# A change to a kernel

A Trainium2 kernel in raw Bass. Each change is traced through the code before it is run; then its result is given, and at the end why.

## The inputs

The reference program's inputs, by name, type and shape:

~~~text
L0_attn_hidden_states: float32 [8, 256, 256]
L0_attn_Wq: float32 [2048, 256]
L0_attn_Wk: float32 [2048, 256]
L0_attn_Wv: float32 [4096, 256]
L0_attn_Wo: float32 [256, 4096]
L0_attn_Wq_conv: float32 [2048, 128, 4]
L0_attn_bq_conv: float32 [2048]
L0_attn_Wk_conv: float32 [2048, 128, 4]
L0_attn_bk_conv: float32 [2048]
L0_attn_Wg: float32 [16, 256]
L0_attn_bg: float32 [16]
L0_attn_Wb: float32 [16, 256]
L0_attn_bb: float32 [16]
L0_ffn_gate_w: float32 [256, 7]
L0_ffn_expert_bias: float32 [7]
L0_ffn_shared_w1: float32 [1, 256, 256]
L0_ffn_shared_w2: float32 [1, 128, 256]
L0_ffn_routed_w1: float32 [7, 256, 256]
L0_ffn_routed_w2: float32 [7, 128, 256]
L1_attn_w_qkv: float32 [768, 256]
L1_attn_w_swiglu: float32 [2048, 256]
L1_attn_w_out: float32 [256, 1024]
L1_ffn_gate_w: float32 [8, 256]
L1_ffn_w1: float32 [8, 176, 256]
L1_ffn_w2: float32 [8, 176, 256]
L1_ffn_w3: float32 [8, 256, 176]
L1_ffn_sw1: float32 [352, 256]
L1_ffn_sw2: float32 [352, 256]
L1_ffn_sw3: float32 [256, 352]
L2_attn_wq: float32 [256, 256]
L2_attn_bq: float32 [256]
L2_attn_wk: float32 [256, 256]
L2_attn_bk: float32 [256]
L2_attn_wv: float32 [256, 256]
L2_attn_bv: float32 [256]
L2_attn_wo: float32 [256, 256]
L2_attn_bo: float32 [256]
L2_ffn_Wsh_up: float32 [2, 256, 128]
L2_ffn_Wsh_down: float32 [2, 128, 256]
L2_ffn_Wrt_up: float32 [16, 256, 128]
L2_ffn_Wrt_down: float32 [16, 128, 256]
L2_ffn_W_router: float32 [256, 16]
L3_attn_Wq: float32 [16, 256]
L3_attn_Wk: float32 [16, 256]
L3_attn_Wog: float32 [256, 256]
L3_attn_Wig: float32 [256, 256]
L3_attn_g_weight: float32 [256]
L3_ffn_W_router: float32 [8, 256]
L3_ffn_W_sgate: float32 [1, 256]
L3_ffn_Ws_gate_up: float32 [256, 1408]
L3_ffn_Ws_down: float32 [704, 256]
L3_ffn_We_gate_up: float32 [8, 256, 352]
L3_ffn_We_down: float32 [8, 176, 256]
~~~

## The kernel

This version passes the check below. Parts that the changes do not touch are left out, as marked.

~~~python
import concourse.bass as bass
from concourse import mybir
from contextlib import ExitStack
F32 = mybir.dt.float32
F32R = mybir.dt.float32r
BF16 = mybir.dt.bfloat16
I32 = mybir.dt.int32
F16 = mybir.dt.float16
ACT = mybir.ActivationFunctionType
ALU = mybir.AluOpType
AX = mybir.AxisListType
P = 128
# ... lines 13 to 16 left out
W = 512
# ... lines 18 to 29 left out
PIECES = 4
# ... lines 31 to 35 left out
PAIR_COL = HEAD_COLS
# ... lines 37 to 55 left out
class Layer:
    def __init__(self, J, act, scale):
        self.J, self.act, self.scale = J, act, scale
        self.cols = 2 * KC * P + D
class Sparse:
    def __init__(self, E, F, J, pre, act, gated, router):
        self.E, self.F, self.J, self.pre, self.act, self.gated, self.router = E, F, J, pre, act, gated, router
        self.ups = 2 if gated else 1
        self.cols = self.ups * KC * P + D
        self.HC = 2 if F > P else 1
        self.hid = F // self.HC
        self.piece = 608 if gated else 512
        self.per = 2 if gated else 1
        self.ecols = self.piece * self.per
        self.base = J * self.cols
        self.width = self.base + E * self.ecols
        self.pieces = J + E * self.per
        self.blocks = (2 * T + E * (P - 1)) // P
        self.steps = NW * J
        self.early = pre * J
        self.late = self.steps - self.early
        self.slots = self.paced()
    def added_in(self, w):
        return max(0, (w + 1) * self.J - self.early)
    def front_of(self, g):
        return max(self.slot_of(GROUP * g + GROUP - 1), self.late + g)
    def slot_of(self, t):
        return self.slots[t]
    def paced(self):
        slots, k = [], 2
        for t in range(NT):
            added = self.added_in(t // (W // P))
            k = max(k, added + 1 if added else 0)
            if slots.count(k) == (1 + k % 2 if k < self.late else 2):
                k += 1
            slots.append(k)
        return slots
class Stage:
    def __init__(self, kind, name, before, tailed):
        self.kind, self.name = kind, name
        self.f = FFNS[name] if kind == 'ffn' else None
        self.m = MOES[name] if kind == 'moe' else None
        self.tailed, self.next = tailed, None
        self.routed = kind == 'moe' or name == 'L0'
        self.router = self.m.router if self.m else 0
        (self.pieces, self.steps, self.ln, self.tr, self.l0, self.moe, self.rt, self.added, self.blocks, self.xd, self.gates) = before
FFNS = {
    'L0': Layer(J=L0_E + 1, act=ACT.Silu, scale=0.5),
    'AFT': Layer(J=L1_DFF // P, act=ACT.Silu, scale=1.0),
}
MOES = {
    'L1': Sparse(E=L1_E, F=L1_I, J=3, pre=2, act=ACT.Silu, gated=True, router=1),
    'L2': Sparse(E=L2_E, F=L2_F, J=L2_SH, pre=3, act=ACT.Gelu, gated=False, router=2),
    'L3': Sparse(E=L3_E, F=L3_I, J=6, pre=2, act=ACT.Silu, gated=True, router=3),
}
FFNW = max(_f.J * _f.cols for _f in FFNS.values())
EXPERTS = NW * L0_E
EARLY_UPS = 2 * len(SHIFTS) + NW
RAW_SLOTS, RAW_COLS = 4, 768
MOEW = max(_m.width for _m in MOES.values())
MAXB = max(_m.blocks for _m in MOES.values())
NBP = 48
# ... lines 118 to 123 stand in the diff
def build(nc, d, out):
    with ExitStack() as ctx:
        def size_of(shape, dt):
            n = 2 if dt in (BF16, F16) else 4
            for s in shape[1:]:
                n *= s
            return -(-n // 64) * 64
        class Region:
            def __init__(self, lo, hi):
                self.hi, self.at = hi, lo
            def put(self, name, shape, dt=F32):
                t = nc.alloc_sbuf_tensor_at(name, shape, dt, offset=self.at)
                self.at += size_of(shape, dt)
                assert self.at <= self.hi, (name, self.at - self.hi)
                return t
        main = Region(-(-nc.sbuf_base // 64) * 64, nc.sbuf_usable_end)
        X = main.put('X', [P, NT, D])
        XTH = main.put('XTH', [P, KC, T], F32R)
        xtl = main.at
        XTL = main.put('XTL', [P, KC, T], F32R)
        RAW = main.put('RAW', [P, RAW_SLOTS, RAW_COLS])
        IDZ = main.put('IDZ', [P, S])
        TAB = main.put('TAB', [P, 2, P])
        ID, BLK, ONE = TAB[:, 0, :], TAB[0:112, 1, 0:112], TAB[0:112, 1, 112:113]
        ONE16 = main.put('ONE16', [P, 16])
        CSH = main.put('CSH', [112, len(SHIFTS)], I32)
        RWS = main.put('RWS', [P, 4, KC, 64], F32R)
        HALVES = main.put('HALVES', [32, 16])
        SEVEN = main.put('SEVEN', [P, 2 * NT], I32)
        SIZES = main.put('SIZES', [P, 8])
        EB = main.put('EB', [P, 8])
        ORD = main.put('ORD', [P, 16])
        ST6 = main.put('ST6', [P, NT, 6])
        MV = main.put('MV', [P, NT, 2])
        VE = main.put('VE', [P, 2 * NT])
        SD = main.put('SD', [P, 2 * NT])
        NB = main.put('NB', [P, NT])
        RS = main.put('RS', [P, 2 * NT])
        TRB = main.put('TRB', [P, 2, P], BF16)
        IOH = main.put('IOH', [P, P], F16)
        IDH = main.put('IDH', [P, NT], F16)
        M128 = main.put('M128', [P, NT])
        RST = main.put('RST', [P, 16, NT])
        W12 = main.put('W12', [P, 2, NT])
        SGT = main.put('SGT', [P, NT])
        POSI = main.put('POSI', [P, 2 * NT], I32)
        IDX = main.put('IDX', [P, NBP], I32)
        EBI = main.put('EBI', [1, NBP], I32)
        xn0 = main.at
        XN = main.put('XN', [P, NT, D])
        a0, a1 = main.at, nc.sbuf_usable_end
        r = Region(a0, a1)
        WH = r.put('WH', [P, FFNW], F32R)
        WL = r.put('WL', [P, FFNW], F32R)
        HID = r.put('HID', [P, L0_E, T])
        sc0 = r.at
# ... lines 180 to 207 left out
        SGS = r.put('SGS', [P, 2, W])
        SHH = r.put('SHH', [P, 2, W], F32R)
        SHL = r.put('SHL', [P, 2, W], F32R)
# ... lines 211 to 255 left out
        HWH = r.put('HWH', [P, 2, ALL_COLS], F32R)
        HWL = r.put('HWL', [P, 2, ALL_COLS], F32R)
# ... lines 258 to 368 left out
        hh_done, h_ready, down_done = sem('hh_done'), sem('h_ready'), sem('down_done')
# ... lines 370 to 397 left out
        pieces = steps = ln = tr = l0 = moe = rt = added = blocks = xd = gates = 0
        for s in STAGES:
            kind, _, name = s.partition(':')
            tailed = len(stages) and stages[-1].kind == 'moe' and kind in ('moe', 'attn1', 'attn2')
            st = Stage(kind, name, (pieces, steps, ln, tr, l0, moe, rt, added, blocks, xd, gates), tailed)
            if tailed:
                stages[-1].next = st
            if kind == 'ffn':
                pieces += st.f.J
                steps += NW * st.f.J
# ... lines 408 to 410 left out
            if kind == 'moe':
                pieces += st.m.pieces
                steps += st.m.steps
                gates += st.m.steps * st.m.gated
# ... lines 415 to 422 left out
            if kind == 'attn0':
                pieces += (HK + 1) * PIECES
                xd += HK * NW
            if kind == 'attn1':
                pieces += KC
                tr += 1
            if kind == 'attn2':
                pieces += 4
                xd += B
            if kind == 'attn3':
                pieces += 10
# ... lines 434 to 442 left out
        def f32(ap):
            return ap.bitcast(F32)
# ... lines 445 to 449 left out
        def xt(k, lo, n):
            return XTH[:, k, bass.ds(lo, n)], XTL[:, k, bass.ds(lo, n)]
# ... lines 452 to 456 left out
        def rows_of(st, t):
            return XNR[:, t % GROUP, :] if st.tailed else XN[:, t, :]
        def banks_of(st):
            return TURN_BANKS if st.routed else RING
        def tables_vector(dve):
# ... lines 462 to 477 left out
            nc.vector.tensor_tensor(RWS[:, :, :, 16:32], RWR[:, :, :, :], f32(RWS[:, :, :, 0:16]), ALU.subtract).then_inc(consts, 1)
        def twice(a):
            return a[:, :].rearrange('p (m t) -> p m t', m=2)
        def front_moments(dve, st, g):
            tiles, part = tiles_of(g)
            if st.tailed:
# ... lines 484 to 511 left out
        def front_norm(act, st, g):
            act.wait_ge(ln_rs, GROUPS * st.ln + g + 1)
            if st.tailed and g:
# ... lines 515 to 520 left out
        def front_store(act, st, g):
            act.wait_ge(xn_ready, st.ln * NT + GROUP * (g + 1))
            rows = XNR[:, :, :] if st.tailed else XN[:, tiles_of(g)[1], :]
            nc.scalar.dma_start(dxn[g * W:(g + 1) * W, :].rearrange('(t p) d -> p t d', p=P), rows).then_inc(xn_out, 16)
        def front_turn(pe, st, p):
# ... lines 526 to 529 left out
            turn_pair(bank[banks[p % len(banks)]], XNR if st.tailed else XN, p, GROUP if st.tailed else NT)
# ... lines 531 to 593 left out
        def pair_low(dve, o, n, p):
            dve.wait_ge(xt_hi, n * HALF + p + 1)
            part = slice(p * 2 * P, (p + 1) * 2 * P)
            nc.vector.tensor_tensor(XTL[:, :, part], o[:, :].rearrange('p (k t) -> p k t', k=KC), f32(XTH[:, :, part]),
                                    ALU.subtract).then_inc(xt_lo, 1)
# ... lines 599 to 610 left out
        def best_two(lo, hi, E):
            n = hi - lo
            le, rk, cb = LE[:, lo:hi, 0:E], RK[:, lo:hi, 0:E], CB[:, lo:hi, 0:E]
            most = SM[:, 2, lo:hi]
# ... lines 615 to 655 left out
        def route0_vector(dve, st):
# ... lines 657 to 663 left out
            step(nc.vector.tensor_scalar(rk, rk, 1.0, None, ALU.subtract))
# ... lines 665 to 677 left out
        def search0_least(dve, st, n):
            dve.wait_ge(nflags, len(SHIFTS) * st.l0 + n + 1)
            step(nc.vector.tensor_scalar(NF[:, :], bank[4][0:112, 0:1], 1.0, 1.0, ALU.max, ALU.subtract))
# ... lines 681 to 691 left out
        def keep0_weights(dve, st, product):
# ... lines 693 to 700 left out
            step(nc.vector.tensor_tensor(flat(KEPT), flat(KEPT), total(1), ALU.subtract))
# ... lines 702 to 710 left out
        def up_tensor(pe, st, j, a, tok):
            ff = st.f
            pe.wait_ge(w_ready, st.pieces + j + 1)
            for m in range(2):
                for k in range(KC):
                    col = j * ff.cols + (m * KC + k) * P
                    last = mm3(bank[2 * m + a][:, :], (WH[:, col:col + P], WL[:, col:col + P]), xt(k, tok, W), k == 0, k == KC - 1)
            return last
        def down_tensor(st, j, a, first, final, low=6):
            col = j * st.f.cols + st.f.cols - D
# ... lines 721 to 726 left out
        def round_tensor(pe, st, i):
            ff = st.f
            before = at(nc.tensor, i, ff.J, st.steps)
            for j in range(ff.J):
                up_tensor(pe, st, j, j % 2, at(nc.tensor, i, W, 0)).then_inc(up_done, 1)
                if j:
                    pe.wait_ge(h_ready, before + j)
# ... lines 734 to 736 left out
        def last_down(pe, st, count):
            pe.wait_ge(h_ready, count)
            down_tensor(st, st.f.J - 1, (st.f.J - 1) % 2, False, True)
        def round_scalar(act, st, i):
            ff = st.f
            before = at(nc.scalar, i, ff.J, st.steps)
            for j in range(ff.J):
# ... lines 744 to 748 left out
                nc.scalar.activation(HH[:, j % 2, :], HF[:, j % 2, :], ACT.Copy).then_inc(hh_done, 1)
        def round_vector(dve, st, i):
            ff = st.f
            before = at(nc.vector, i, ff.J, st.steps)
            for j in range(ff.J):
# ... lines 754 to 761 left out
                dve.wait_ge(hh_done, before + (j + 1))
                nc.vector.tensor_tensor(HL[:, LOW_SLOT[a], :], HF[:, a, :], f32(HH[:, a, :]), ALU.subtract).then_inc(h_ready, 1)
        def add_result(st, tile, low=6):
# ... lines 765 to 773 left out
        def aft_tensor(pe, st):
            pe.wait_ge(xt_lo, st.tr * HALF)
            rounds(pe, round_tensor, st)
            last_down(pe, st, st.steps + NW * st.f.J)
        def aft_vector(dve, st):
            rounds(dve, round_vector, st)
            dve.wait_ge(down_done, st.steps + NW * st.f.J)
# ... lines 781 to 785 left out
        def l0_tensor(pe, st):
            front_tensor(pe, st)
            def up(s):
                w, j = (s, 0) if s < NW else expert_of(s - NW)
                if s >= 2:
                    pe.wait_ge(h_done, st.steps + s - 1)
                up_tensor(pe, st, j, s % 2, w * W).then_inc(up_done, 1)
            def shared_out(w):
                pe.wait_ge(h_ready, st.steps + w + 1)
# ... lines 795 to 797 left out
            def down(i):
# ... lines 799 to 805 left out
                pe.wait_ge(h_ready, st.steps + NW + i + 1)
# ... lines 807 to 828 left out
        def l0_scalar(act, st):
            front_scalar(act, st)
            route0_scalar(act, st)
            def silu(s):
                act.wait_ge(up_done, st.steps + s + 1)
                nc.scalar.activation(GS[:, s % 2, :], bank[s % 2][:, :], ACT.Silu).then_inc(act_done, 1)
            def shared_high(w):
                if w >= 2:
                    act.wait_ge(down_done, st.steps + w - 1)
                act.wait_ge(h_done, st.steps + w + 1)
                nc.scalar.activation(HH[:, w % 2, :], HF[:, w % 2, :], ACT.Copy).then_inc(hh_done, 1)
            def high(i):
                w, j = expert_of(i)
                act.wait_ge(down_done, st.steps + NW + max(i - 2, 0))
                act.wait_ge(h_done, st.steps + NW + i + 1)
                nc.scalar.activation(HH[:, i % 3, :], HID[:, j - 1, w * W:(w + 1) * W], ACT.Copy).then_inc(hh_done, 1)
# ... lines 845 to 867 left out
        def l0_pool(pool, st):
            for i in range(EXPERTS):
                w, j = expert_of(i)
                pool.wait_ge(h_ready, st.steps + NW + i)
                pool.wait_ge(down_done, st.steps + NW + max(i - 2, 0))
                pool.wait_ge(hh_done, st.steps + NW + i + 1)
                nc.gpsimd.tensor_tensor(HL[:, LOW_SLOT[i % 3], :], HID[:, j - 1, w * W:(w + 1) * W], f32(HH[:, i % 3, :]),
                                        ALU.subtract).then_inc(h_ready, 1)
        def l0_vector(dve, st):
            front_vector(dve, st)
            route0_vector(dve, st)
            def product(s):
                w, j = (s, 0) if s < NW else expert_of(s - NW)
                o = HID[:, j - 1, w * W:(w + 1) * W] if j else HF[:, s % 2, :]
                dve.wait_ge(act_done, st.steps + s + 1)
                nc.vector.tensor_tensor(o, GS[:, s % 2, :], bank[2 + s % 2][:, :], ALU.mult).then_inc(h_done, 1)
            def shared_low(w):
                if w >= 2:
                    dve.wait_ge(down_done, st.steps + w - 1)
                dve.wait_ge(hh_done, st.steps + w + 1)
                nc.vector.tensor_tensor(HL[:, LOW_SLOT[w % 2], :], HF[:, w % 2, :], f32(HH[:, w % 2, :]), ALU.subtract).then_inc(h_ready, 1)
            def shared_in(w):
                dve.wait_ge(down_done, st.steps + w + 1)
                add_result(st, w * (W // P)).then_inc(shared_done, 1)
            def added(i):
                w, j = expert_of(i)
                dve.wait_ge(down_done, st.steps + NW + i + 1)
# ... lines 895 to 905 left out
            shared_low(0)
            scores0_kept(dve, st, 1, 1)
            shared_low(1)
            for n in range(SEARCH):
# ... lines 910 to 916 left out
                if 1 <= n < 3:
                    shared_low(n + 1)
# ... lines 919 to 959 left out
        def shared_up(pe, st, s):
            m = st.m
            w, j = divmod(s, m.J)
            if w == 0:
                pe.wait_ge(w_ready, st.pieces + j + 1)
            for u in range(m.ups):
                for k in range(KC):
                    col = j * m.cols + (u * KC + k) * P
# ... lines 968 to 970 left out
        def shared_down(pe, st, s):
            m = st.m
            w, j = divmod(s, m.J)
            col = j * m.cols + m.cols - D
            pe.wait_ge(h_ready, st.steps + s + 1)
            if j == 0 and st.added + w:
                pe.wait_ge(shared_added, st.added + w)
            for u in range(W // P):
                hid = slice(u * P, (u + 1) * P)
                last = mm3(bank[6 + u // 2][:, (u % 2) * D:(u % 2 + 1) * D],
                           (SHH[:, s % 2, hid], SHL[:, s % 2, hid]), (MWH[:, col:col + D], MWL[:, col:col + D]),
# ... lines 982 to 996 left out
        def moe_tensor(pe, st):
            m = st.m
            F2 = m.ups * m.F
            if not st.tailed:
                front_tensor(pe, st)
            for s in range(m.early):
# ... lines 1003 to 1013 left out
            if m.early == 6:
                moe_inverse(pe, st, 2)
            shared_down(pe, st, m.early - 1)
            if m.early == 6:
# ... lines 1018 to 1059 left out
            pe.wait_ge(w_ready, st.pieces + m.pieces)
            cols = []
            for b in range(m.blocks + 3 * LAGS):
                if b < m.blocks:
                    if b % CHUNK == 0:
                        cols += expert_columns(m, b)
                    turn(b)
                if LAGS <= b < m.blocks + LAGS:
                    up(b - LAGS, cols[b - LAGS])
                if 2 * LAGS <= b < m.blocks + 2 * LAGS:
                    turn_hidden(b - 2 * LAGS)
                if 3 * LAGS <= b:
                    down(b - 3 * LAGS, cols[b - 3 * LAGS])
            nx = st.next
            for k in range(m.front_of(GROUPS - 1) + (5 if nx else 1)):
# ... lines 1075 to 1086 left out
                if k < m.late:
                    shared_up(pe, st, m.early + k)
                if 1 <= k <= m.late:
                    shared_down(pe, st, m.early + k - 1)
# ... lines 1091 to 1096 left out
        def shared_scalar(act, st, s):
            a = s % 2
            act.wait_ge(up_done, st.steps + s + 1)
            nc.scalar.activation(SGS[:, a, :], bank[a][:, :], st.m.act).then_inc(act_done, 1)
            if st.m.gated:
                act.wait_ge(h_done, st.gates + s + 1)
            else:
                act.wait_ge(act_done, st.steps + s + 1)
            nc.scalar.activation(SHH[:, a, :], SGS[:, a, :], ACT.Copy).then_inc(hh_done, 1)
        def piece_of(m, j):
            return (j * m.cols, m.cols) if j < m.J else (m.base + (j - m.J) * m.piece, m.piece)
        def pieces_by(m, s):
            return m.pieces if s == m.early else max(min(m.J, 4), -(-m.pieces * s // m.early))
        def pieces_high(act, st, lo, hi):
            for j in range(lo, hi):
                n = st.pieces + j
                at_, cols = piece_of(st.m, j)
                act.wait_ge(raw_in[n % RAW_SLOTS], 16 * (n // RAW_SLOTS + 1))
                nc.scalar.activation(MWH[:, at_:at_ + cols], RAW[:, n % RAW_SLOTS, 0:cols], ACT.Copy).then_inc(w_hi, 1)
        def moe_scalar(act, st):
            m = st.m
            if not st.tailed:
                front_scalar(act, st)
            if st.tailed:
# ... lines 1121 to 1128 left out
            for s in range(m.early):
                shared_scalar(act, st, s)
                if st.tailed:
                    pieces_high(act, st, pieces_by(m, s), pieces_by(m, s + 1))
# ... lines 1133 to 1158 left out
            for k in range(m.front_of(GROUPS - 1) + (4 if nx else 1)):
                if k < m.late:
                    shared_scalar(act, st, m.early + k)
# ... lines 1162 to 1187 left out
        def moe_shift(dve, st):
# ... lines 1189 to 1192 left out
            nc.vector.tensor_tensor(ML1[:, :, 0:E], lg, MS[:, 0, :].unsqueeze(2).to_broadcast([P, NT, E]), ALU.subtract).then_inc(routed, 1)
# ... lines 1194 to 1196 left out
            dve.wait_ge(r_exp, st.moe + 1)
            step(nc.vector.tensor_reduce(MS[:, 1, :], me, AX.X, ALU.add))
            step(nc.vector.reciprocal(MS[:, 1, :], MS[:, 1, :]))
            step(nc.vector.scalar_tensor_tensor(me, me, 0.5, MS[:, 1, :].unsqueeze(2).to_broadcast([P, NT, E]), ALU.mult, ALU.mult))
            moe_best(st, 0)
        def moe_second(dve, st):
            E = st.m.E
            step(nc.vector.scalar_tensor_tensor(MT[:, :, 0:E], MM[:, 0, :, 0:E], -4.0, ME[:, :, 0:E], ALU.mult, ALU.add))
            moe_best(st, 1)
            nc.vector.tensor_tensor(MB[:, 0:E, :].rearrange('p e t -> p t e'), MM[:, 0, :, 0:E], MM[:, 1, :, 0:E], ALU.add).then_inc(routed, 1)
        def moe_places(dve, st):
            E = st.m.E
            flat = lambda t: t[:, 0:E, :].rearrange('p e t -> p (e t)')
            before, totals = slots_of(st, 0, E), slots_of(st, 1, E)
            dve.wait_ge(r_prefix, st.moe + 1)
            step(nc.vector.tensor_tensor_scan(flat(SCN), flat(RST), bank[COUNT][:, 256:256 + E * NT], 0.0, ALU.mult, ALU.add))
            some = PRD[:, 0, 0:E, :]
            step(nc.vector.tensor_tensor(some, SCN[:, 0:E, NT - 1:NT].to_broadcast([P, E, NT]),
                                         M128[:, :].unsqueeze(1).to_broadcast([P, E, NT]), ALU.is_gt))
            step(nc.vector.tensor_reduce(NBL[:, 0:E], some, AX.X, ALU.add))
            step(nc.vector.tensor_tensor_scan(CBE[:, 0:E], ONE16[:, 0:E], NBL[:, 0:E], 0.0, ALU.mult, ALU.add))
            step(nc.vector.tensor_tensor(EBE[:, 0:E], CBE[:, 0:E], NBL[:, 0:E], ALU.subtract))
            step(nc.vector.tensor_tensor(SCN[:, 0:E, :], SCN[:, 0:E, :], totals, ALU.subtract))
            step(nc.vector.tensor_tensor(SCN[:, 0:E, :], SCN[:, 0:E, :], before, ALU.add))
            step(nc.vector.scalar_tensor_tensor(SCN[:, 0:E, :], EBE[:, 0:E].unsqueeze(2).to_broadcast([P, E, NT]), float(P),
                                                SCN[:, 0:E, :], ALU.mult, ALU.add))
        def moe_slots(dve, st):
            E = st.m.E
            step(nc.vector.tensor_tensor(PRD[:, :, :, 0:E], MM[:, :, :, 0:E],
                                         SCN[:, 0:E, :].rearrange('p e t -> p t e').unsqueeze(1).to_broadcast([P, 2, NT, E]), ALU.mult))
            step(nc.vector.tensor_reduce(POS[:, :].rearrange('p (c t) -> p c t', c=2), PRD[:, :, :, 0:E], AX.X, ALU.add))
            step(nc.vector.tensor_copy(POSI[:, :], POS[:, :]))
            step(nc.vector.tensor_tensor(PBI[:, :], POSI[:, :], SEVEN[:, :], ALU.logical_shift_right))
            nc.vector.tensor_tensor(BLH[:, :], PBI[:, :], ONE16[:, 0:1].to_broadcast([P, 2 * NT]), ALU.mult)
            step(nc.vector.scalar_tensor_tensor(LOH[:, :], PBI[:, :], -float(P), POS[:, :], ALU.mult, ALU.add))
        def moe_hot(dve, st, c):
            chunks = 2 * NT // CHUNK
            cols = slice(c * CHUNK, (c + 1) * CHUNK)
            tiles = slice(c * CHUNK % NT, c * CHUNK % NT + CHUNK)
            if c >= 2:
                dve.wait_ge(r_hot_read, chunks * st.moe + c - 1)
            step(nc.vector.tensor_tensor(HOT[:, :, :], BLH[:, cols].unsqueeze(2).to_broadcast([P, CHUNK, NBP]),
                                         IOH[:, 0:NBP].unsqueeze(1).to_broadcast([P, CHUNK, NBP]), ALU.is_equal))
            step(nc.vector.tensor_tensor(AHOT[:, c % 2, :, :], HOT[:, :, :],
                                         IDH[:, tiles].unsqueeze(2).to_broadcast([P, CHUNK, NBP]), ALU.mult))
            nc.vector.tensor_tensor(BHOT[:, c % 2, :, :], LOH[:, cols].unsqueeze(2).to_broadcast([P, CHUNK, P]),
                                    IOH[:, :].unsqueeze(1).to_broadcast([P, CHUNK, P]), ALU.is_equal).then_inc(r_hot, 1)
        def moe_experts(dve, st):
            m = st.m
            ebc = EBC[:, :, 0:m.E]
            step(nc.vector.tensor_tensor(ebc, IOH[0:1, 0:NBP].unsqueeze(2).to_broadcast([1, NBP, m.E]),
                                         CBE[0:1, 0:m.E].unsqueeze(1).to_broadcast([1, NBP, m.E]), ALU.is_ge))
            step(nc.vector.tensor_reduce(EBF[:, :], ebc, AX.X, ALU.add))
            ecols, base = (SIZES[0:1, 2 * m.router + i:2 * m.router + i + 1].to_broadcast([1, NBP]) for i in range(2))
            step(nc.vector.scalar_tensor_tensor(EBF[:, :], EBF[:, :], float(m.E - 1), ecols, ALU.min, ALU.mult))
            nc.vector.tensor_tensor(EBI[:, :], EBF[:, :], base, ALU.add).then_inc(routed, 1)
# ... lines 1253 to 1270 stand in the diff
                o = bank[6 + q][:, :].rearrange('p (t d) -> p t d', t=2)
                tile = w * (W // P) + 2 * q
                if st.name == 'L3':
                    for t in range(2):
                        x = X[:, tile + t, :]
                        last = nc.vector.scalar_tensor_tensor(x, o[:, t, :], SGT[:, tile + t:tile + t + 1], x, ALU.mult, ALU.add)
                else:
                    x = X[:, tile:tile + 2, :]
                    last = nc.vector.scalar_tensor_tensor(x, o, 0.5, x, ALU.mult, ALU.add)
            last.then_inc(shared_added, 1)
        def combine(dve, st, t, c):
            n = NT * st.moe + t
            x = X[:, t, :]
            weighted = YG[:, (2 * n + c) % YGS, :]
            if c == 0:
                if t % (W // P) == 0:
                    dve.wait_ge(shared_added, st.added + t // (W // P) + 1)
                dve.wait_ge(y_in[n % (YGS // 2)], 32 * (n // (YGS // 2) + 1))
                nc.vector.scalar_tensor_tensor(x, weighted, W12[:, 0, t:t + 1], x, ALU.mult, ALU.add).then_inc(half_added, 1)
            else:
                dve.wait_ge(half_added, n + 1)
                nc.vector.scalar_tensor_tensor(x, weighted, W12[:, 1, t:t + 1], x, ALU.mult, ALU.add).then_inc(x_done, 1)
        def moe_vector(dve, st):
            m = st.m
            if not st.tailed:
                front_vector(dve, st)
# ... lines 1297 to 1303 stand in the diff
                    moe_second(dve, st)
                if s == 1:
                    moe_places(dve, st)
                if s == 2:
                    moe_slots(dve, st)
                    moe_hot(dve, st, 0)
                if s == 3:
                    moe_hot(dve, st, 1)
                    moe_experts(dve, st)
                if s == 4:
                    moe_hot(dve, st, 2)
                if s == 5:
                    moe_hot(dve, st, 3)
                if s == (5 if m.early == 6 else 7):
                    moe_index(dve, st)
            shared_add(dve, st, m.pre - 1)
            def low(b):
                n = st.blocks + b
                dve.wait_ge(b_xhi, n + 1)
                nc.vector.tensor_tensor(GL[:, b % DEEP, :], bank[X_BANK[b % 2]][:, 0:D], f32(GH[:, b % DEEP, :]),
                                        ALU.subtract).then_inc(b_xlo, 1)
            def product(b):
                dve.wait_ge(b_act, st.blocks + b + 1)
                nc.vector.tensor_tensor(HB[:, b % DEEP, 0:m.F], HB[:, b % DEEP, 0:m.F], bank[UP_BANK[b % 2]][:, m.F:2 * m.F], ALU.mult).then_inc(b_hid, 1)
            def hidden_low(b):
                dve.wait_ge(b_hhi, st.blocks + b + 1)
                nc.vector.tensor_tensor(HTL[0:m.hid, b % DEEP, 0:m.HC, :],
                                        bank[TURNED_BANK[b % 2]][0:m.hid, 0:m.HC * P].rearrange('p (c t) -> p c t', t=P),
                                        f32(HTH[0:m.hid, b % DEEP, 0:m.HC, :]), ALU.subtract).then_inc(b_hlo, 1)
            def keep(b):
                n = st.blocks + b
                dve.wait_ge(b_down, n + 1)
                if n >= 3:
                    dve.wait_ge(y_out[n % 3], 16 * (n // 3))
                nc.vector.tensor_copy(YS[:, n % 3, :], bank[DOWN_BANK[b % 2]][:, 0:D]).then_inc(b_kept, 1)
            for b in range(m.blocks + 3 * LAGS):
                if b < m.blocks:
                    low(b)
                if m.gated and LAGS <= b < m.blocks + LAGS:
                    product(b - LAGS)
                if 2 * LAGS <= b < m.blocks + 2 * LAGS:
                    hidden_low(b - 2 * LAGS)
                if 3 * LAGS <= b:
                    keep(b - 3 * LAGS)
            nx = st.next
            for k in range(m.front_of(GROUPS - 1) + (3 if nx else 1)):
                tiles = [t for t in range(NT) if k == m.slot_of(t)]
                if k < m.late:
                    shared_product(dve, st, m.early + k)
                for g in range(GROUPS if nx else 0):
                    done = m.front_of(g)
                    if k == done + 1:
                        front_deviations(dve, nx, g)
                    if k == done + 2:
                        front_low(dve, nx, 2 * g)
                        front_low(dve, nx, 2 * g + 1)
# ... lines 1360 to 1366 stand in the diff
                for t in tiles:
                    combine(dve, st, t, 1)
# ... lines 1369 to 1385 stand in the diff
                n = st.blocks + b
                if n >= XGS:
                    pool.wait_ge(b_turned, n - XGS + 1)
                nc.gpsimd.indirect_dma_start(MXG[:, n % XGS, :], None, dxn, bass.IndirectOffsetOnAxis(ap=IDX[:, b:b + 1], axis=0)
                                             ).then_inc(x_in[n % XGS], 16)
            last = st.blocks + m.blocks
            for i in range(3):
                pool.wait_ge(y_out[i], 16 * ((last - i + 2) // 3))
            for t in range(NT):
                if t >= YGS // 2:
                    pool.wait_ge(x_done, st.xd + t - YGS // 2 + 1)
                for c in range(2):
                    i = 2 * (NT * st.moe + t) + c
                    nc.gpsimd.indirect_dma_start(YG[:, i % YGS, :], None, dyo[0:m.blocks * P, :],
                                                 bass.IndirectOffsetOnAxis(ap=POSI[:, c * NT + t:c * NT + t + 1], axis=0)
                                                 ).then_inc(y_in[i // 2 % (YGS // 2)], 16)
        def moe_sync(sp, st):
            m = st.m
            for j in range(m.pieces):
                n = st.pieces + j
                if n >= RAW_SLOTS:
                    sp.wait_ge(w_ready, n - RAW_SLOTS + 1)
                if j < m.J:
                    sp.dma_start(RAW[:, n % RAW_SLOTS, 0:m.cols], d['s' + st.name][j, :, :]).then_inc(raw_in[n % RAW_SLOTS], 16)
                else:
                    sp.dma_start(RAW[:, n % RAW_SLOTS, 0:m.piece], d['e' + st.name][j - m.J, :, :]).then_inc(raw_in[n % RAW_SLOTS], 16)
            for b in range(m.blocks):
                n = st.blocks + b
                sp.wait_ge(b_kept, n + 1)
                sp.dma_start(dyo[b * P:(b + 1) * P, :], YS[:, n % 3, :]).then_inc(y_out[n % 3], 16)
        def gates_tensor(pe, st, n):
            if n == 0:
                pe.wait_ge(prepared, 6)
            pe.wait_ge(xt_lo, st.tr * HALF + 2 * n + 2)
            for k in range(KC):
                last = mm3(bank[n][0:2 * HK, :], (WBGH[:, k, :], WBGL[:, k, :]), xt(k, n * W, W), k == 0, k == KC - 1)
            if n == NW - 1:
                last.then_inc(gates_t, 1)
        def attn0_tensor(pe, st):
            nc.tensor.sem_inc(pv_done, NW)
            def scores(s, done):
                pe.wait_ge(qk_ready, done * 2 + 2 * (s + 1))
                if not (isinstance(done, int) and done + s == 0):
                    pe.wait_ge(x_done, done + (st.xd + s))
                for b in range(2):
                    t0 = b * S
                    mm3(bank[6 + b][:, 0:S], (KH[:, t0:t0 + P], KL[:, t0:t0 + P]),
                        (QH[:, t0:t0 + S], QL[:, t0:t0 + S]), True, True)
                    last = mm3(bank[6 + b][:, S:TRI], (KH[:, t0 + P:t0 + S], KL[:, t0 + P:t0 + S]),
                               (QH[:, t0 + P:t0 + S], QL[:, t0 + P:t0 + S]), True, True)
                last.then_inc(sc_done, 1)
            def result(s, done):
                a = s % 2
                pe.wait_ge(p_ready, done + (s + 1))
                for b in range(2):
                    o = bank[6 + b]
                    v = lambda t: (VH[:, a, 2 * b + t, :], VL[:, a, 2 * b + t, :])
                    p = lambda lo: (PH[:, b, lo:lo + P], PL[:, b, lo:lo + P])
# ... lines 1444 to 1447 left out
            def pair(i):
# ... lines 1449 to 1451 left out
                pieces = at(nc.tensor, i, 2 * PIECES, st.pieces)
                def weights(hh, col, n=P):
                    return HWH[:, hh, col:col + n], HWL[:, hh, col:col + n]
                for s in range(STEPS):
                    hh, n = divmod(s, NW)
                    if n == 0:
                        pe.wait_ge(w_ready, pieces + PIECES * (hh + 1))
# ... lines 1459 to 1513 left out
        def attn0_scalar(act, st):
# ... lines 1515 to 1522 left out
            def pair(i):
# ... lines 1524 to 1526 left out
                for s in range(STEPS):
# ... lines 1528 to 1541 left out
                    for q in PIECES_AT[n]:
                        act.wait_ge(raw_in[q], at(nc.scalar, i, 32, 16 * (st.pieces // PIECES + hh + 2)))
# ... lines 1544 to 1568 left out
        def attn0_prepare(dve, st):
            for hi in (QPH, QPL):
                nc.vector.memset(hi[:, :, 0:CK - 1].bitcast(F32), 0.0).then_inc(prepared, 1)
            for hi in (KEH, KEL):
                nc.vector.memset(hi[:, :, :, 0:1].bitcast(F32), 0.0).then_inc(prepared, 1)
# ... lines 1574 to 1576 left out
            nc.vector.tensor_tensor(WBGL[:, :, :], WBG[:, :, :], f32(WBGH[:, :, :]), ALU.subtract).then_inc(prepared, 1)
        def attn0_vector(dve, st):
# ... lines 1579 to 1588 left out
            def values_lo(s, o, done):
                dve.wait_ge(v_hi, done * 2 + (2 * s + o + 1))
                return nc.vector.tensor_tensor(VL[:, s % 2, 2 * o:2 * o + 2, :], bank[4 + o][:, :].rearrange('p (t d) -> p t d', t=2),
                                               f32(VH[:, s % 2, 2 * o:2 * o + 2, :]), ALU.subtract)
# ... lines 1593 to 1598 left out
            def scores_lo(s, done):
                dve.wait_ge(p_hi, done + (s + 1))
                nc.vector.tensor_tensor(PL[:, :, :], PF[:, :, :], f32(PH[:, :, :]), ALU.subtract).then_inc(p_ready, 1)
# ... lines 1602 to 1608 left out
            def pair(i):
# ... lines 1610 to 1612 left out
                for s in range(STEPS):
                    hh, n = divmod(s, NW)
                    if n == 0:
                        dve.wait_ge(m_hi, heads + (hh + 1))
                        nc.vector.tensor_tensor(ML[:, :, :], bank[4][:, :].rearrange('p (k d) -> p k d', k=KC),
                                                f32(MH[:, :, :]), ALU.subtract).then_inc(m_ready, 1)
                    dve.wait_ge(pre_hi, done * 3 + (3 * s + 1))
                    nc.vector.tensor_tensor(QPL[:, :, CK - 1:CK - 1 + S], bank[0][:, :].rearrange('p (b t) -> p b t', b=2),
                                            f32(QPH[:, :, CK - 1:CK - 1 + S]), ALU.subtract).then_inc(pre_ready, 1)
# ... lines 1622 to 1624 left out
                    nc.vector.tensor_tensor(DF[:, 0, :, 1:H2], pre[:, 1, :, 0:H2 - 1], evens()[:, :, 1:H2], ALU.subtract)
                    nc.vector.tensor_tensor(DF[:, 1, :, :], pre[:, 1], evens(), ALU.subtract).then_inc(d_done, 1)
                    dve.wait_ge(pre_hi, done * 3 + (3 * s + 3))
                    nc.vector.tensor_tensor(KEL[:, EVEN, :, 1:1 + H2], pre[:, 0], f32(KEH[:, EVEN, :, 1:1 + H2]),
                                            ALU.subtract).then_inc(pre_ready, 1)
# ... lines 1630 to 1649 left out
        def attn0_pool(pool, st):
            def tap_sums(parity, pairs):
                taps = RAW[:, 1, 0:CK * P].rearrange('p (j two c) -> p j two c', two=2, c=P)
                both = RAW[:, 1:RAW_SLOTS:2, PIECE:PIECE + P]
                hi, lo = (a[:, parity, PAIR_COL:PAIR_COL + 2 * P].rearrange('p (j c) -> p j c', c=P) for a in (HWH, HWL))
                nc.gpsimd.tensor_tensor(both, taps[:, :, 0, :], taps[:, :, 1, :], ALU.add).then_inc(pair_split, 1)
                nc.gpsimd.tensor_tensor(hi, taps[:, :, 0, :], taps[:, :, 1, :], ALU.add).then_inc(pair_split, 1)
                pool.wait_ge(pair_split, pairs + 2)
                nc.gpsimd.tensor_tensor(lo, both, f32(hi), ALU.subtract)
            def piece_lo(parity, slot, split):
                part = slice(slot * PIECE, (slot + 1) * PIECE)
                pool.wait_ge(w_hi, split)
                nc.gpsimd.tensor_tensor(HWL[:, parity, part], RAW[:, slot, 0:PIECE], f32(HWH[:, parity, part]),
                                        ALU.subtract).then_inc(w_ready, 1)
            rounds = st.pieces // PIECES
            for q in range(PIECES):
# ... lines 1666 to 1669 left out
                piece_lo(0, q, st.pieces + q + 1)
            pool.wait_ge(ld_c, 160)
            nc.gpsimd.tensor_copy(HBIAS[:, 0, :], CBIAS[:, 0, :]).then_inc(bias_in, 1)
            with pool.Fori(0, PAIRS) as i:
                done = nc.gpsimd.snap(i * STEPS)
                for s in range(STEPS):
                    hh, n = divmod(s, NW)
                    pool.wait_ge(d_hi, done + (s + 1))
                    nc.gpsimd.tensor_tensor(KEL[:, 0:2, :, 1:1 + H2], DF[:, :, :, :], f32(KEH[:, 0:2, :, 1:1 + H2]),
                                            ALU.subtract).then_inc(d_lo, 1)
# ... lines 1680 to 1684 left out
                    for q in PIECES_AT[n]:
                        piece_lo(1 - hh, q, done + (st.pieces + PIECES * (hh + 1) + q + 1))
# ... lines 1687 to 1689 left out
                    for q, (src, hi, lo) in enumerate(((QG, QH, QL), (KS, KH, KL))):
                        pool.wait_ge(qk_hi, done * 2 + (2 * s + q + 1))
                        nc.gpsimd.tensor_tensor(lo[:, :], src[:, :], f32(hi[:, :]), ALU.subtract).then_inc(qk_ready, 1)
        def attn0_sync(sp, st):
# ... lines 1694 to 1696 left out
            for q in range(PIECES):
                sp.wait_ge(w_ready, st.pieces + q - RAW_SLOTS + 1)
# ... lines 1699 to 1703 left out
            def spread_rows(n, rows, gates):
                cols = slice(n * W, (n + 1) * W)
                sp.dma_start(BB[:, cols], dgates[rows, cols].to_broadcast([P, W])).then_inc(rows_in[n], 16)
                sp.dma_start(GB[:, cols], dgates[gates, cols].to_broadcast([P, W])).then_inc(rows_in[n], 16)
            for n in range(NW):
                spread_rows(n, slice(0, 1), slice(HK, HK + 1))
            with sp.Fori(0, PAIRS) as i:
                for hh in range(2):
                    for q in range(PIECES):
                        sp.wait_ge(w_ready, i * (2 * PIECES) + (st.pieces + PIECES * (hh + 1) + q - RAW_SLOTS + 1))
# ... lines 1714 to 1740 left out
        def attn1_tensor(pe, st):
            pe.wait_ge(w_ready, st.pieces + KC)
# ... lines 1743 to 1859 left out
        def attn1_pool(pool, st):
# ... lines 1861 to 1864 left out
            for t in range(NT):
# ... lines 1866 to 1868 left out
                nc.gpsimd.tensor_tensor(WFL[:, t % 4, :], WF[:, t % 4, :], f32(WFH[:, t % 4, :]), ALU.subtract).then_inc(aft_pool, 1)
# ... lines 1870 to 1906 left out
        def attn2_tensor(pe, st):
# ... lines 1908 to 1975 left out
            def values(quad):
# ... lines 1977 to 1982 left out
                for lo, left in ((0, lambda t, i, j: VX[:, t, QUAD * c + i, j, :]), (S, lambda t, i, j: ONEX[:, j, :])):
                    for t, (all_q, cols) in enumerate(((slice(0, S), slice(0, S)), (slice(P, S), slice(S, TRI)))):
                        for n in range(QUAD * quad, QUAD * quad + QUAD):
                            _, i, j = place_of(n)
                            o = bank[2][32 * i:32 * i + 32, lo:lo + S]
                            last = nc.tensor.matmul(o[:, all_q], left(t, i, j), PT[:, n % RING3, cols], start=lo == 0 and t == 0 and r == 0,
                                                    stop=lo == S and t == 1 and r == PER_HALF - 1)
                last.then_inc(s_pv, QUAD)
            pe.wait_ge(xt_lo, (st.tr + 1) * HALF)
            pe.wait_ge(w_ready, st.pieces + 4)
# ... lines 1993 to 2043 left out
        def attn2_vector(dve, st):
            def low(half):
                dve.wait_ge(qk_high, 2 * (half + 1))
                for m in range(2):
                    c = half % KC
                    nc.vector.scalar_tensor_tensor(QKL[:, m, c, :], bank[1][:, m * S:(m + 1) * S], ABIAS[:, m, c:c + 1],
                                                   f32(QKH[:, m, c, :]), ALU.add, ALU.subtract).then_inc(qk_low, 1)
# ... lines 2051 to 2066 left out
            def over_least(n):
                dve.wait_ge(s_masked, n + 1)
                part = SX[:, n % RING2, 0:P]
                nc.vector.tensor_scalar(part, part, MN[:, n % RING2, 0:1], None, ALU.subtract).then_inc(s_less0, 1)
# ... lines 2071 to 2113 left out
        def attn2_pool(pool, st):
# ... lines 2115 to 2126 left out
            def over_least(n):
                pool.wait_ge(s_masked, n + 1)
                part = SX[:, n % RING2, P:TRI]
                nc.gpsimd.tensor_scalar(part, part, MN[:, n % RING2, 1:2], None, ALU.subtract).then_inc(s_less1, 1)
            def result_low(half):
                c = half % KC
                pool.wait_ge(o_hi, half + 1)
                nc.gpsimd.tensor_tensor(OTL[:, c, :], ON[:, c, :], f32(OTH[:, c, :]), ALU.subtract).then_inc(o_lo, 1)
# ... lines 2135 to 2152 left out
        def attn3_tensor(pe, st):
            pe.wait_ge(xt_lo, (st.tr + 1) * HALF)
            for m in range(2):
                for k in range(KC):
                    for b in range(B):
                        n = (m * KC + k) * B + b
                        w = slice(n % 4 * P, (n % 4 + 1) * P)
                        if n % 4 == 0:
                            pe.wait_ge(w_ready, st.pieces + n // 4 + 1)
# ... lines 2162 to 2164 left out
            pe.wait_ge(w_ready, st.pieces + 10)
# ... lines 2166 to 2205 left out
        def attn3_scalar(act, st):
            for n in range(POOL_PIECES, 10):
                slot = st.pieces + n
# ... lines 2209 to 2238 left out
        def attn3_vector(dve, st):
            dve.wait_ge(w_ready, st.pieces + POOL_PIECES)
            for n in range(POOL_PIECES, 10):
                dve.wait_ge(gw_hi, n - POOL_PIECES + 1)
                nc.vector.tensor_tensor(GWL[:, n, :], RAW[:, (st.pieces + n) % RAW_SLOTS, 0:512], f32(GWH[:, n, :]),
                                        ALU.subtract).then_inc(w_ready, 1)
# ... lines 2245 to 2272 left out
            with dve.Fori(0, B // 2) as i:
# ... lines 2274 to 2277 left out
                for a in range(2):
                    dve.wait_ge(go_hi, two + (a + 1))
                    nc.vector.tensor_tensor(GTL[:, a, :, :], bank[2 + a][:, :].rearrange('p (c t) -> p c t', c=KC), f32(GTH[:, a, :, :]),
                                            ALU.subtract).then_inc(go_lo, 1)
# ... lines 2282 to 2305 left out
        def load_pieces(sp, st, src, count, cols):
            for j in range(count):
                n = st.pieces + j
                if n >= RAW_SLOTS:
                    sp.wait_ge(w_ready, n - RAW_SLOTS + 1)
                sp.dma_start(RAW[:, n % RAW_SLOTS, 0:cols], src[j, :, :]).then_inc(raw_in[n % RAW_SLOTS], 16)
        @block.sync
        def _(sp):
# ... lines 2314 to 2324 left out
            for st in stages:
                if st.kind == 'ffn':
                    load_pieces(sp, st, d['w' + st.name], st.f.J, st.f.cols)
# ... lines 2328 to 2348 left out
        def split_pieces(pool, st, count, cols, hi, lo):
            for j in range(count):
                n = st.pieces + j
                slot = RAW[:, n % RAW_SLOTS, 0:cols]
                pool.wait_ge(raw_in[n % RAW_SLOTS], 16 * (n // RAW_SLOTS + 1))
                nc.gpsimd.tensor_copy(hi(j), slot).then_inc(w_hi, 1)
                pool.wait_ge(w_hi, n + 1)
                nc.gpsimd.tensor_tensor(lo(j), slot, f32(hi(j)), ALU.subtract).then_inc(w_ready, 1)
        @block.gpsimd
        def _(pool):
            for st in stages:
                if st.xd:
                    pool.wait_ge(x_done, st.xd)
                if st.kind == 'moe':
                    moe_pool(pool, st)
# ... lines 2364 to 2373 left out
                if st.kind == 'ffn':
                    cols = st.f.cols
                    split_pieces(pool, st, st.f.J, cols, lambda j: WH[:, j * cols:(j + 1) * cols],
                                 lambda j: WL[:, j * cols:(j + 1) * cols])
# ... lines 2378 to 2380 left out
        def _(pe):
            pe.wait_ge(ld_c, 112)
            for st in stages:
# ... lines 2384 to 2389 left out
                if st.kind.startswith('attn') and not st.tailed:
# ... lines 2391 to 2400 left out
        def _(act):
            for st in stages:
# ... lines 2403 to 2408 left out
                if st.kind.startswith('attn') and not st.tailed:
# ... lines 2410 to 2419 left out
        def _(dve):
            for st in stages:
# ... lines 2422 to 2429 left out
                if st.kind.startswith('attn') and not st.tailed:
# ... lines 2431 to 2535 left out
~~~

## The check

Each version is built for the chip and then run in the instruction-level simulator with its race detector on. The run must end, and the outputs must be finite and agree with the reference within bounds. A version can fail by a data race, a semaphore race, a deadlock, NaN or inf, wrong values, a read of memory that it has not written, or a refusal by the build. The simulator fills memory that was never written with NaN and refuses most reads of bytes that still belong to an earlier tile.

## Change 1, to the kernel above

~~~diff
--- before.py
+++ after.py
@@ -118,6 +118,7 @@
 CHUNK = 8
 XGS, YGS = 4, 8
 LAGS, DEEP = 2, 3
+LOWS_BY_VECTOR = 2
 GROUP = W // P
 GROUPS = NT // GROUP
 STAGES = ['ffn:L0','attn0','ffn:L0','moe:L1','attn1','ffn:AFT','moe:L1','moe:L2','attn2','moe:L2','moe:L3','attn3','moe:L3']
@@ -1253,18 +1254,17 @@
         def moe_index(dve, st):
             dve.wait_ge(r_hot_read, 2 * NT // CHUNK * (st.moe + 1))
             nc.vector.tensor_copy(IDX[:, :], bank[LOGIT][:, INDEX_COL:INDEX_COL + NBP]).then_inc(routed, 1)
-        def shared_vector(dve, st, s):
-            shared_product(dve, st, s)
-            shared_low(dve, st, s)
         def shared_product(dve, st, s):
             a = s % 2
             dve.wait_ge(act_done, st.steps + s + 1)
             if st.m.gated:
                 nc.vector.tensor_tensor(SGS[:, a, :], SGS[:, a, :], bank[2 + a][:, :], ALU.mult).then_inc(h_done, 1)
-        def shared_low(dve, st, s):
+        def shared_low(queue, engine, st, s):
             a = s % 2
-            dve.wait_ge(hh_done, st.steps + s + 1)
-            nc.vector.tensor_tensor(SHL[:, a, :], SGS[:, a, :], f32(SHH[:, a, :]), ALU.subtract).then_inc(h_ready, 1)
+            queue.wait_ge(hh_done, st.steps + s + 1)
+            if s in (LOWS_BY_VECTOR, st.m.early):
+                queue.wait_ge(h_ready, st.steps + s)
+            engine.tensor_tensor(SHL[:, a, :], SGS[:, a, :], f32(SHH[:, a, :]), ALU.subtract).then_inc(h_ready, 1)
         def shared_add(dve, st, w):
             dve.wait_ge(down_done, st.steps + st.m.J * (w + 1))
             for q in range(2):
@@ -1297,7 +1297,9 @@
             moe_shift(dve, st)
             moe_first(dve, st)
             for s in range(m.early):
-                shared_vector(dve, st, s)
+                shared_product(dve, st, s)
+                if s < LOWS_BY_VECTOR:
+                    shared_low(dve, nc.vector, st, s)
                 if s % m.J == 0 and s:
                     shared_add(dve, st, s // m.J - 1)
                 if s == 0:
@@ -1360,7 +1362,7 @@
                 for t in tiles:
                     combine(dve, st, t, 0)
                 if k < m.late:
-                    shared_low(dve, st, m.early + k)
+                    shared_low(dve, nc.vector, st, m.early + k)
                 for w in range(m.pre, NW):
                     if k == m.added_in(w):
                         shared_add(dve, st, w)
@@ -1369,17 +1371,24 @@
                 for g in range(GROUPS if nx else 0):
                     if k == m.front_of(g):
                         front_moments(dve, nx, g)
-        def moe_pool(pool, st):
-            m = st.m
-            for j in range(m.pieces):
+        def pieces_low(pool, st, lo, hi):
+            for j in range(lo, hi):
                 n = st.pieces + j
-                at_, cols = piece_of(m, j)
+                at_, cols = piece_of(st.m, j)
                 if not st.tailed:
                     pool.wait_ge(raw_in[n % RAW_SLOTS], 16 * (n // RAW_SLOTS + 1))
                     nc.gpsimd.tensor_copy(MWH[:, at_:at_ + cols], RAW[:, n % RAW_SLOTS, 0:cols]).then_inc(w_hi, 1)
                 pool.wait_ge(w_hi, n + 1)
                 nc.gpsimd.tensor_tensor(MWL[:, at_:at_ + cols], RAW[:, n % RAW_SLOTS, 0:cols], f32(MWH[:, at_:at_ + cols]),
                                         ALU.subtract).then_inc(w_ready, 1)
+        def moe_pool(pool, st):
+            m = st.m
+            pieces_low(pool, st, 0, m.pieces if not st.tailed else min(m.J, 4))
+            for s in range(m.early):
+                if s >= LOWS_BY_VECTOR:
+                    shared_low(pool, nc.gpsimd, st, s)
+                if st.tailed:
+                    pieces_low(pool, st, pieces_by(m, s), pieces_by(m, s + 1))
             pool.wait_ge(xn_out, 16 * GROUPS * (st.moe + 1))
             pool.wait_ge(routed, 4 * st.moe + 4)
             for b in range(m.blocks):
~~~

### Trace

1. The diff, in order.
   - A constant `LOWS_BY_VECTOR = 2`.
   - `shared_vector` is removed. `shared_low` takes a queue and an engine, and gains a wait on `h_ready` at `s` equal to 2 or `m.early`. It touches SHL, SGS, SHH, `hh_done` and `h_ready`.
   - In `moe_vector`, `shared_product` stays for every early step, and `shared_low` is called only for s = 0, 1.
   - The late loop calls `shared_low(dve, nc.vector, ...)`.
   - The weight loop of `moe_pool` becomes `pieces_low(lo, hi)`. `moe_pool` interleaves it with `shared_low` for s >= 2, touching RAW, MWH, MWL, `w_hi` and `w_ready`.

2. Piece coverage. Untailed stages call `pieces_low(0, m.pieces)`, and the loop adds none. Tailed stages begin with `min(m.J, 4)`. `pieces_by(m, 0)` is `max(min(m.J, 4), 0)`, the same number. Each trip ends where the next begins, and `pieces_by(m, m.early)` returns `m.pieces`. For L3, J = 6 and early = 12, so the first call covers 0..3 and the last trip ends at `m.pieces`. Every `w_ready` increment is made once and in order. The scalar queue uses the same boundaries in its loop; its opening call is in lines left out. The coverage is exact.

3. Does `h_ready` keep its meaning? PE waits for `st.steps + s + 1` in `shared_down`. Steps 0 and 1 are incremented by Vector. Pool's s = 2 waits for `st.steps + 2`, so both Vector lows have finished. Pool then runs s = 3 to early-1 in queue order. At s = early Vector waits for `st.steps + early`, which all Pool lows must have met. For L1, J = 3 and pre = 2: Vector gives 1, 2, Pool gives 3, 4, 5, 6, then Vector waits for 6 and gives 7. Later lows are Vector's alone, so the next stage's first low follows them on the same queue. Two engines never have increments outstanding together, which closes the semaphore race question.

4. Can Pool read SGS too early? In a gated stage Vector writes the product into `SGS[:, a, :]` with `h_done`; Scalar waits for `h_done`, writes SHH and increments `hh_done`. Pool waits for `hh_done >= st.steps + s + 1`. Both reads therefore follow both writes. In ungated L2, Scalar waits for its own `act_done` before the copy, and the same `hh_done` reaches Pool. The wait is on an engine instruction's completion count, so the data is there.

5. Can SGS or SHH be overwritten while Pool reads? For s = 2, slot 0, the next writer is Scalar's activation for s = 4, which waits for `up_done` at 5. The issue order between ups and downs is in lines 1003 to 1013, left out. The tail loop prints up(k) followed by down(k-1), and after the early loop `shared_down(pe, st, m.early - 1)` stands alone, which fits the same order. Under it up(4) follows down(2), and down(2) waits for `h_ready` at 3, which is Pool's low(2). The writer is behind the read by the same chain that served Vector.

6. Can Pool overwrite SHL under PE? Pool's s = 3 writes slot 1, last read by down(1). `hh_done` at 4 needs `up_done` at 4, and up(3) follows down(1) on PE. The Trainium skill says matmuls start and complete in program order, so down(1) has finished. For Vector's s = early, slot `early % 2` was written by Pool at early-2. The explicit wait for `h_ready` orders the two writes, and the `hh_done` chain covers down(early-2).

7. Removing lows from Vector also removes an implicit order: a low used to follow the product on one queue. Can up(s+2) overwrite `bank[2 + a]` while product(s) reads it? down(s) needs low(s), low(s) needs `hh_done`, and for gated stages Scalar issued that copy after `h_done` at s+1. Product(s) is thus complete before up(s+2). The bank hazard is closed through Scalar instead.

8. Deadlock in an untailed stage. At L1, s = 3, Vector's `shared_add(0)` waits for `down_done` at 3, which needs down(2) and Pool's low(2). Pool reaches low(2) after all pieces. Those need `raw_in`, and `moe_sync` loads need only `w_ready` at n-3, which Pool itself increments. Nothing there waits for Vector's later work. Pool's later wait for `routed` stands after the lows, so Vector can reach `moe_index`.

9. Deadlock in a tailed stage. Pool's low(s) waits for Scalar's `shared_scalar(s)`, and the pieces Pool splits afterwards are made high by Scalar after that same call. Pool's order matches Scalar's. For a group of more than four pieces, Scalar's piece n needs `raw_in`, which needs Pool's piece n-4. Pool is past low(s) by then because `hh_done` came first. Low(2) also needs Vector's low(1), which needs `hh_done` at 2. That needs Scalar's pieces of trip 0, which Pool handles before its trip 2. Between low(0) and low(1) Vector runs only `moe_second` and product(1).

10. Could a shared step need a weight piece that Pool holds back behind it? L3's up(4) needs piece 4 and up(5) piece 5. Scalar already places piece 4 after `shared_scalar(s)` of some trip s, and Pool adds only low(s) of the same trip. With E unseen, the limit is that the piece appears before trip 4. Scalar's unchanged schedule has exactly this limit, and low(s) with s < 4 needs nothing of up(4). No new cycle forms.

11. Legality. Operands are `[128, 512]` SBUF tensors: SHL is F32R, SGS is F32, and SHH is viewed as F32. No PSUM operand goes to Pool, which the Trainium skill page on PSUM forbids. `l0_pool` has the same subtract into an F32R slot. No Pool instruction reads what another just wrote in other partitions, since the subtract stays within each partition. Sharing ports with Vector costs time only.

12. Names and allocations. `pieces_by` and `piece_of` are defined above in `build`, and `m.early` exists. The visible caller of `shared_vector` is replaced. No buffer grows. After Pool's loop the waits for `xn_out` and `routed` are unchanged.

13. Weighing. The riskiest new access is Pool's write of SHL beside Vector's at the two handovers; `queue.wait_ge(h_ready, st.steps + s)` at s = 2 and s = early orders them. Every other chain passes through `hh_done` and `h_ready`. The remaining doubt is the unseen PE order and unseen callers. The forecast is a pass.

Verdict before the run: it passes the check (chance of passing: 90 in 100).

### Result

The version passed the check. It also gave the right result on a Trainium2 chip.

## Why change 1 passed

A near version failed with a semaphore race:

~~~text
SemaphoreRace: Pool (I-2660) increments semaphore 168:h_ready from 122 to 123 and is not ordered after PE (I-15368)'s wait for it >= 122, which can be met by DVE (I-39376) (incremented it to 122) and also by this update: on hardware the wait may pass after either.
~~~

From that version to this one:

~~~diff
--- before.py
+++ after.py
@@ -1263,4 +1263,6 @@
             a = s % 2
             queue.wait_ge(hh_done, st.steps + s + 1)
+            if s in (LOWS_BY_VECTOR, st.m.early):
+                queue.wait_ge(h_ready, st.steps + s)
             engine.tensor_tensor(SHL[:, a, :], SGS[:, a, :], f32(SHH[:, a, :]), ALU.subtract).then_inc(h_ready, 1)
         def shared_add(dve, st, w):
~~~

The weakest place is where `h_ready` passes from Vector to Pool. Vector makes lows 0 and 1, Pool the later early ones, and PE's `shared_down(s)` waits for `st.steps + s + 1`. Pool's low(2) otherwise waits only for `hh_done`, which does not itself prove that Vector's low(1) has incremented. In an ungated stage `shared_product` makes no `h_done` increment on Vector, so that chain can bypass low(1).

`if s in (LOWS_BY_VECTOR, st.m.early): queue.wait_ge(h_ready, st.steps + s)` closes this: Pool cannot increment until the count is already `st.steps + 2`. At `st.m.early` the same line covers the return to Vector.

The near version lacks exactly these two lines. Its message has Pool raising `h_ready` from 122 to 123 without order after PE's wait for 122, which DVE should meet. That fits s = 2 with `st.steps` = 120. The stage is not named, likely ungated L2. The deciding rule comes from the message: a wait must not be open to meeting by either of two unordered updates. The kernel before the change made all these shared lows on Vector. SGS, SHH and SHL reuse remains guarded by the `hh_done`, `h_ready` and PE order chain, partly in left-out lines. The accepted version also gave the right result on the chip; the near version on a chip is not run.

The trace in hindsight. Step 3 decided it: Pool's low(2) waits for `st.steps + 2`, and Vector's return at `m.early` waits for Pool's last early count. For L1 the recount is 1, 2 by Vector, 3 to 6 by Pool, then 7 by Vector. Steps 5, 6 and 7 rest on the early PE order in lines 1003 to 1013, steps 2, 9 and 10 partly on Scalar's opening call and unseen piece counts. The pass settles the doubts about unseen callers and deadlock for this configuration; it does not show the left-out lines themselves.

To carry over. When increments of one counting semaphore move partly to another engine, check each handover for a wait on the old engine's last count before the new engine's first increment, or for an order of that increment after the waits which the old engine's last count meets, especially where the other chain can bypass the old engine.
